# A change to a kernel

A Trainium2 kernel in Tile for eight cores. Each change is traced through the code before it is run; then its result is given, and at the end why.

## The inputs

From the reference program:

~~~python
kernel_name = 'mk_sandwich_d1_jaxref_r8_e312d3'
~~~

The reference program's inputs, by name, type and shape, before any split over the cores:

~~~text
L0_attn_x: bfloat16 [16, 256, 128]
L0_attn_W_qkv: bfloat16 [128, 384]
L0_attn_b_qkv: bfloat16 [384]
L0_attn_W_out: bfloat16 [128, 128]
L0_attn_b_out: bfloat16 [128]
L0_ffn_Wfc_s: bfloat16 [128, 512]
L0_ffn_bfc_s: bfloat16 [512]
L0_ffn_Wproj_s: bfloat16 [512, 128]
L0_ffn_bproj_s: bfloat16 [128]
L0_ffn_Wr: bfloat16 [128, 8]
L0_ffn_Wfc: bfloat16 [8, 128, 512]
L0_ffn_bfc: bfloat16 [8, 512]
L0_ffn_Wproj: bfloat16 [8, 512, 128]
L0_ffn_bproj: bfloat16 [8, 128]
~~~

## The kernel

This version passes the check below.

~~~python
import math
import concourse.bass as bass
import concourse.tile as tile
from concourse import mybir
from concourse.ap import dram_disjoint_views
from concourse.kernels.custom_comms.operand import get_peer_info
from concourse.libnrt import PhysicalAddress, logical_to_physical_core_id
F32 = mybir.dt.float32
F16 = mybir.dt.float16
BF16 = mybir.dt.bfloat16
U32 = mybir.dt.uint32
ALU = mybir.AluOpType
ACT = mybir.ActivationFunctionType
P = 128
D = 128
NB = 2
NT = 4
H = 16
NE = 8
C = 4
HID = C * P
SCALE = 8 ** -0.5
CH = 64
EPS_HI = 134 * 2.0 ** -27
def input_shard_spec():
    return {"L0_attn_x": (("core_a", "core_b", "hbm"), None, None)}
def kernel(tc, ins, outs):
    nc = tc.nc
    out = outs[0]
    x = ins["L0_attn_x"]
    with (
        tc.sbuf_pool(name="const", bufs=1) as cp,
        tc.sbuf_pool(name="wts", bufs=1) as wp,
        tc.sbuf_pool(name="act", bufs=1) as ap,
        tc.sbuf_pool(name="work", bufs=3) as wk,
        tc.psum_pool(name="ph", bufs=2) as ph,
        tc.psum_pool(name="pa", bufs=2) as pa,
        tc.psum_pool(name="py", bufs=2) as py,
    ):
        nc.scalar.preload_act_table_set("natural_log_exp_and_others")
        x_sb = ap.tile([P, NB, 2, D], BF16, name="x_sb")
        xr = x[:, :, :].rearrange("b (p j) d -> b p j d", j=2)
        wqkv = wp.tile([P, 3 * D], BF16, name="wqkv")
        brow = wp.tile([P, 3 * D], BF16, name="brow")
        borow = wp.tile([P, D], BF16, name="borow")
        nc.sync.dma_start(out=x_sb[:, 0, :, :], in_=xr[0])
        for s, eng in enumerate((nc.scalar, nc.sync)):
            eng.dma_start(out=x_sb[64 * s:64 * s + 64, 1, :, :], in_=x[1].rearrange("(i q s) d -> s q i d", i=2, s=2)[s])
        nc.scalar.dma_start(out=wqkv[:], in_=ins["L0_attn_W_qkv"][:, :])
        def zero(t, eng=None):
            (eng or nc.vector).memset(t.bitcast(F32), 0.0)
        zero(brow[:])
        nc.sync.dma_start(out=brow[0:1, :], in_=ins["L0_attn_b_qkv"][None, :])
        onesr = cp.tile([P, P], F16, name="onesr")
        zero(onesr[:])
        nc.vector.memset(onesr[0:1, :], 1.0)
        nc.vector.memset(onesr[64:65, :], 1.0)
        epsd = cp.tile([P, H * 2], BF16, name="epsd")
        zero(epsd[:], nc.gpsimd)
        nc.gpsimd.memset(epsd[0:1, :], EPS_HI)
        nc.gpsimd.memset(epsd[64:65, :], 1e-6 - EPS_HI)
        ident = cp.tile([P, P], F16, name="ident")
        zero(ident[:])
        hblk = cp.tile([P, H], F32, name="hblk")
        nc.vector.memset(hblk[:], 1.0)
        mask01 = cp.tile([P, NB, CH], F16, name="mask01")
        negm = cp.tile([P, NB, CH], BF16, name="negm")
        zero(negm[:])
        zero(borow[:], nc.gpsimd)
        zrow = cp.tile([1, HID], BF16, name="zrow")
        zero(zrow[:], nc.gpsimd)
        wout = wp.tile([P, D], BF16, name="wout")
        nc.sync.dma_start(out=wout[:], in_=ins["L0_attn_W_out"][:, :])
        nc.sync.dma_start(out=borow[0:1, :], in_=ins["L0_attn_b_out"][None, :])
        wrr = wp.tile([P, 2, NE], BF16, name="wrr")
        nc.sync.dma_start(out=wrr[:, 0, :], in_=ins["L0_ffn_Wr"][:, :])
        nc.sync.dma_start(out=wrr[:, 1, :], in_=ins["L0_ffn_Wr"][P - 1:P, :].broadcast_to([P, NE]))
        wraw = wp.tile([P, 9, HID], BF16, name="wraw")
        wlast = wp.tile([P, 9, HID], BF16, name="wlast")
        wfc = [wp.tile([P, HID], F16, name=f"wfc{e}") for e in range(9)]
        wpj = wp.tile([P, 9, C, D], BF16, name="wpj")
        bpj = wp.tile([P, D], BF16, name="bpj")
        zero(bpj[:], nc.gpsimd)
        L = P - 1
        nc.sync.dma_start(out=wlast[L:P, :, :], in_=zrow[:].unsqueeze(1).broadcast_to([1, 9, HID]))
        nc.sync.dma_start(out=wraw[L:P, 1:9, :], in_=ins["L0_ffn_bfc"][None, :, :])
        nc.sync.dma_start(out=wraw[L:P, 0, :], in_=ins["L0_ffn_bfc_s"][None, :])
        for lo, hi in ((0, 2), (2, 5), (5, 8)):
            n = hi - lo
            nc.sync.dma_start(out=wraw[0:L, lo + 1:hi + 1, :], in_=ins["L0_ffn_Wfc"][lo:hi, 0:L, :].rearrange("e k h -> k e h"))
            nc.sync.dma_start(out=wlast[0:L, lo + 1:hi + 1, :],
                              in_=ins["L0_ffn_Wfc"][lo:hi, L:P, :].rearrange("e k h -> k e h").broadcast_to([L, n, HID]))
            nc.sync.dma_start(out=wpj[:, lo + 1:hi + 1, :, :],
                              in_=ins["L0_ffn_Wproj"][lo:hi, :, :].rearrange("e (p c) d -> p e c d", c=C))
        nc.sync.dma_start(out=wraw[0:L, 0, :], in_=ins["L0_ffn_Wfc_s"][0:L, :])
        nc.sync.dma_start(out=wlast[0:L, 0, :], in_=ins["L0_ffn_Wfc_s"][L:P, :].broadcast_to([L, HID]))
        nc.sync.dma_start(out=wpj[:, 0, :, :], in_=ins["L0_ffn_Wproj_s"][:, :].rearrange("(p c) d -> p c d", c=C))
        nc.sync.dma_start(out=bpj[1:9, :], in_=ins["L0_ffn_bproj"][:, :])
        nc.sync.dma_start(out=bpj[0:1, :], in_=ins["L0_ffn_bproj_s"][None, :])
        nc.gpsimd.affine_select(out=ident[:], in_=ident[:], compare_op=ALU.not_equal, fill=1.0, base=0,
                                pattern=[[-1, P]], channel_multiplier=1)
        epsc = cp.tile([P, 1], F32, name="epsc")
        nc.gpsimd.memset(epsc[:], 1e-5)
        lnc = cp.tile([P, 1], F32, name="lnc")
        nc.gpsimd.memset(lnc[:], math.log(2.0 / D))
        for c in range(2):
            sl = slice(c * CH, (c + 1) * CH)
            nc.gpsimd.affine_select(out=negm[sl, 0, :], in_=negm[sl, 0, :], compare_op=ALU.is_ge, fill=-1.0e30, base=0,
                                    pattern=[[1, CH]], channel_multiplier=-1)
        nc.gpsimd.affine_select(out=hblk[:], in_=hblk[:], compare_op=ALU.is_ge, fill=0.0, base=0,
                                pattern=[[-8, H]], channel_multiplier=1)
        nc.gpsimd.affine_select(out=hblk[:], in_=hblk[:], compare_op=ALU.is_ge, fill=0.0, base=7,
                                pattern=[[8, H]], channel_multiplier=-1)
        hsel = cp.tile([P, 4], F32, name="hsel")
        identb = cp.tile([P, P], BF16, name="identb")
        vflat = [ap.tile([P, 2 * H * 2 * 9], F16, name=f"vblk{b}") for b in range(NB)]
        vblk = [v[:].rearrange("p (i h c e) -> p i h c e", i=2, h=H, c=2) for v in vflat]
        for b in range(NB):
            zero(vflat[b][:])
            for c in range(2):
                nc.gpsimd.memset(vblk[b][c * CH:(c + 1) * CH, :, :, c, 8:9], 1.0)
        iota8 = cp.tile([P, NE], F32, name="iota8")
        nc.gpsimd.iota(iota8[:], pattern=[[1, NE]], base=0, channel_multiplier=0,
                       allow_small_or_imprecise_dtypes=True)
        pm = cp.tile([P, 2, 2], F32, name="pm")
        nc.vector.memset(pm[:, 0, :], 0.5)
        nc.vector.memset(pm[:, 1, :], -0.5)
        neghalf = cp.tile([P, NT], F32, name="neghalf")
        nc.gpsimd.memset(neghalf[:], -0.5)
        gate = [ap.tile([P, 2, 9], F32, name=f"gate{b}") for b in range(NB)]
        gh = [ap.tile([P, 2, P], F16, name=f"gh{b}") for b in range(NB)]
        for b in range(NB):
            nc.gpsimd.memset(gate[b][:], 1.0)
            zero(gh[b][:], nc.gpsimd)
        wqs = cp.tile([P, D], F16, name="wqs")
        bqs = cp.tile([P, D], F16, name="bqs")
        nc.gpsimd.tensor_scalar(out=bqs[:], in0=brow[:, 0:D], scalar1=SCALE, scalar2=0.0, op0=ALU.mult, op1=ALU.add)
        nc.gpsimd.tensor_scalar(out=wqs[:], in0=wqkv[:, 0:D], scalar1=SCALE, scalar2=0.0, op0=ALU.mult, op1=ALU.add)
        for c in range(4):
            mv = negm[32 * c:32 * c + 32, 1, :].rearrange("p (s q) -> p s q", s=2)
            nc.gpsimd.affine_select(out=mv, in_=mv, compare_op=ALU.is_ge, fill=-1.0e30, base=-(c % 2),
                                    pattern=[[1, 2], [2, CH // 2]], channel_multiplier=-2)
        def rsqrt_pool(dst, var):
            ve = wk.tile([P, 2], F32, name="ve")
            n = var.shape[1]
            nc.vector.tensor_scalar(out=ve[:, 0:n], in0=var, scalar1=1e-5, scalar2=None, op0=ALU.add)
            nc.gpsimd.tensor_tensor(out=dst, in0=ve[:, 0:n], in1=neghalf[:, 0:n], op=ALU.pow)
        def rsqrt_act(dst, var):
            n = var.shape[1]
            lnv = wk.tile([P, 2], F32, name="lnv")
            nc.scalar.activation(lnv[:, 0:n], var, ACT.Ln, bias=epsc[:])
            nc.scalar.activation(dst, lnv[:, 0:n], ACT.Exp, scale=-0.5)
        x1 = [[ap.tile([P, D], F32, name=f"x1_{b}{i}") for i in range(2)] for b in range(NB)]
        xf = [[ap.tile([P, D], F16, name=f"xf{b}{i}") for i in range(2)] for b in range(NB)]
        for b in range(NB):
            for i in range(2):
                nc.gpsimd.memset(xf[b][i][:, D - 1:D], 1.0)
        xfT = [ap.tile([P, 2 * P], F16, name=f"xfT{b}") for b in range(NB)]
        acc = [[ap.tile([P, D], F32, name=f"acc{b}{i}") for i in range(2)] for b in range(NB)]
        accB = [ap.tile([P, D], F32, name=f"accB{i}") for i in range(2)]
        accBh = [ap.tile([P, D], F16, name=f"accBh{i}") for i in range(2)]
        out0 = ap.tile([P, 2, D], BF16, name="out0")
        out1 = [ap.tile([P, D], BF16, name=f"out1{i}") for i in range(2)]
        wr = wp.tile([P, NE], F16, name="wr")
        S = [dict() for _ in range(NB)]
        def gather(cc, sem, dst, src):
            for arm in tc.SwitchCoreId([mybir.EngineType.Pool]):
                rank = arm.logical % 8
                first = arm.logical - rank
                at = [PhysicalAddress.from_phys(logical_to_physical_core_id(first + r, arm.node_id_4), node_id=arm.node_id_4)
                      for r in range(8)]
                to = get_peer_info(at[rank], at[0])
                for s in range(2):
                    cc.remote_dma(dst[:, rank, s * D:(s + 1) * D], src[64 * s:64 * s + 64, :], remote_sem=sem, pid=to.peer_pid,
                                  routing_id=to.peer_routing_id, dma_engine_mask=to.peer_dma_mask)
                if rank == 0:
                    cc.wait_entry_barrier(synchronizes=[dst[:]])
                    arrivals = sum(bin(get_peer_info(at[r], at[0]).peer_dma_mask).count("1") for r in range(8))
                    cc.wait_inc(sem, 2 * arrivals, acquire=[dst[:]])
        hgs = {}
        ones2 = onesr[:].unsqueeze(1).broadcast_to([P, 2, P])
        def warm(n, pool, tag):
            w = pool.tile([P, 4, P], F32, name=tag)
            for _ in range(n):
                nc.tensor.matmul(w[:], lhsT=onesr[:], rhs=onesr[:].unsqueeze(1).broadcast_to([P, 4, P]), start=True, stop=True)
        def warm_s(b, n):
            for _ in range(n):
                nc.tensor.matmul(S[b]["ko"][:, 288:512], lhsT=onesr[:], rhs=ones2[:, :, 0:112], start=False, stop=True, skip_group_check=True)
        def warm_o(b, n):
            for _ in range(n):
                nc.tensor.matmul(S[b]["ko"][:, 0:256], lhsT=onesr[:], rhs=ones2, start=True, stop=True, skip_group_check=True)
        def ln1_bn(b, i):
            if i == 0:
                S[b]["mv"] = wk.tile([P, 2, 2], F32, name="mv")
                S[b]["rs"] = wk.tile([P, 2], F32, name="rs")
                S[b]["st1"] = [wk.tile([P, 6], F32, name="st", bufs=8) for _ in range(2)]
            nc.vector.bn_stats(out=S[b]["st1"][i][:], in_=x_sb[:, b, i, :])
        def ln1_fin(b):
            for i in range(2):
                nc.vector.bn_aggr(out=S[b]["mv"][:, i, :], in_=S[b]["st1"][i][:])
            rsqrt_act(S[b]["rs"][:], S[b]["mv"][:, :, 1])
        def ln1_apply(b):
            mv, rs = S[b]["mv"], S[b]["rs"]
            xn = wk.tile([P, 2, D], F16, name="xn", bufs=2)
            if b == 0:
                S[1]["tp2"] = S[0]["tp2"] = pa.tile([P, NB, 2, P], F16, name="a")
            tp = S[b]["tp2"][:, b, :, :]
            for i in range(2):
                nc.vector.tensor_scalar(out=xn[:, i, :], in0=x_sb[:, b, i, :], scalar1=mv[:, i, 0:1], scalar2=rs[:, i:i + 1],
                                        op0=ALU.subtract, op1=ALU.mult)
                nc.tensor.transpose(tp[:, i, :], xn[:, i, :], ident[:])
            S[b]["tp"] = tp
        def xnt(b, copy):
            xnT = wk.tile([P, 256], F16, name="xnT", bufs=2)
            if b == 0:
                copy(xnT[:].rearrange("k (p j) -> k j p", j=2), S[b]["tp"])
            else:
                copy(xnT[:].rearrange("k (j c s q) -> k j s c q", j=2, c=2, s=2),
                     S[b]["tp"].rearrange("k j (s c q) -> k j s c q", c=2, s=2))
            S[b]["xnT"] = xnT
        def q_bias(b, q_ps, k_ps, one_bank):
            nc.tensor.matmul(k_ps, lhsT=brow[:, D:2 * D], rhs=ones2, start=True, stop=False, skip_group_check=True)
            nc.tensor.matmul(q_ps, lhsT=bqs[:], rhs=ones2, start=not one_bank, stop=False, skip_group_check=True)
            S[b]["qk"] = [q_ps, k_ps]
        def v_bias(b, v_ps):
            nc.tensor.matmul(v_ps[:], lhsT=onesr[:], rhs=brow[:, 2 * D:3 * D].unsqueeze(1).broadcast_to([P, 2, D]),
                             start=True, stop=False, skip_group_check=True)
            S[b]["v"] = v_ps
        def qk(b):
            xnT, qk_ps = S[b]["xnT"], S[b]["qk"]
            nc.tensor.matmul(qk_ps[0], lhsT=wqs[:], rhs=xnT[:], start=False, stop=True, skip_group_check=True)
            nc.tensor.matmul(qk_ps[1], lhsT=wqkv[:, D:2 * D], rhs=xnT[:], start=False, stop=True, skip_group_check=True)
        def expj(b, j):
            ee = wk.tile([P, 256], F16, name="eej", bufs=2)
            nc.scalar.activation(ee[:], S[b]["qk"][j], ACT.Exp)
            S[b].setdefault("ee", {})[j] = ee[:]
        def expf(b, both):
            ee = wk.tile([P, 2, 256], F16, name="ee", bufs=1)
            nc.scalar.activation(ee[:], both, ACT.Exp)
            S[b]["ee"] = [ee[:, j, :] for j in range(2)]
            S[b]["eef"] = ee[:]
        def vmm(b):
            xnT, v_ps = S[b]["xnT"], S[b]["v"]
            for i in range(2):
                nc.tensor.matmul(v_ps[:, i, :], lhsT=xnT[:, i * P:(i + 1) * P], rhs=wqkv[:, 2 * D:3 * D],
                                 start=False, stop=True, skip_group_check=True)
        def vev(b, c, copy):
            sl = slice(c * CH, (c + 1) * CH)
            copy(vblk[b][sl, :, :, c, 0:8], S[b]["v"][sl, :, :].rearrange("p i (h e) -> p i h e", h=H))
        def ee_min(ee):
            nc.vector.tensor_scalar(out=ee, in0=ee, scalar1=1.0, scalar2=1e-4, op0=ALU.min, op1=ALU.add)
        def feat(b, j):
            nm = "qk"[j] + "T"
            dst = ap.tile([P, 256], F16, name=f"{nm}{b}")
            S[b][nm] = dst
            nc.vector.scalar_tensor_tensor(out=dst[:], in0=S[b]["qk"][j], scalar=1.0001, in1=S[b]["ee"][j],
                                           op0=ALU.add, op1=ALU.max)
        def qx_new(b):
            S[b]["qx"] = ap.tile([P, 4, 256], F16, name=f"qx{b}")
        def qxa(b, j):
            nc.scalar.activation(S[b]["qx"][:, j, :], S[b]["qT"][:], ACT.Copy, scale=hsel[:, j:j + 1])
        def qxv(b, j, eng=None):
            (eng or nc.vector).tensor_scalar(out=S[b]["qx"][:, j, :], in0=S[b]["qT"][:], scalar1=hsel[:, j:j + 1], scalar2=None, op0=ALU.mult)
        def kt(b, pool, tag):
            ko = pool.tile([P, 512], F32, name=tag)
            S[b]["ko"] = ko
            S[b]["o"] = ko[:, 0:288].rearrange("p (h c e) -> p h c e", h=H, c=2)
            ktp = ko[:, 384:512].bitcast(F16).rearrange("p (i n) -> p i n", i=2)
            for i in range(2):
                nc.tensor.transpose(ktp[:, i, :], S[b]["kT"][:, i * P:(i + 1) * P], ident[:])
            S[b]["ktp"] = ktp
        def ktev(b):
            ktok = ap.tile([P, 2, P], F16, name=f"ktok{b}")
            nc.vector.tensor_copy(ktok[:], S[b]["ktp"])
            S[b]["ktok"] = ktok
        def sc_new(b):
            s0 = ph.tile([P, 2, 2, 4, CH], F32, name="h")
            s1 = ph.tile([P, 2, 2, 4, CH], F32, name="h")
            at = [s0[:, 0, :, :, :], s0[:, 1, :, :, :], s1[:, 0, :, :, :], s1[:, 1, :, :, :]]
            S[b]["s"] = {r: at[n] for n, r in enumerate(((0, 1, 2, 3), (1, 2, 3, 0))[b])}
            S[b]["PT"] = [wk.tile([P, 2, 4, CH], F16, name=f"PT{r}", bufs=2) for r in range(4)]
        def sc_mask(b, rs=(2, 3, 1)):
            for r in rs:
                nc.tensor.matmul(S[b]["s"][r], lhsT=identb[:], rhs=negm[:, b, :].unsqueeze(1).broadcast_to([P, 8, CH]), start=True, stop=False, skip_group_check=True)
        def sc(b):
            kT, qx, sps = S[b]["kT"], S[b]["qx"], S[b]["s"]
            for i in range(2):
                for c in range(2):
                    for r in range(4):
                        t0 = i * P + c * CH
                        nc.tensor.matmul(sps[r][c * CH:(c + 1) * CH, i, :, :],
                                         lhsT=kT[32 * r:32 * r + 32, t0:t0 + CH],
                                         rhs=qx[32 * r:32 * r + 32, :, t0:t0 + CH],
                                         start=(r == 0 and i == 0), stop=(i == 1), skip_group_check=True)
        def relu_r(b, r):
            nc.scalar.activation(S[b]["PT"][r][:], S[b]["s"][r], ACT.Relu)
        def relu_i(b, r, i):
            nc.scalar.activation(S[b]["PT"][r][:, i, :, :], S[b]["s"][r][:, i, :, :], ACT.Relu)
        def maskv(b):
            nc.vector.tensor_tensor(out=S[b]["PT"][0][:], in0=S[b]["s"][0],
                                    in1=mask01[:, b, :].unsqueeze(1).unsqueeze(1).broadcast_to([P, 2, 4, CH]), op=ALU.mult)
        def states(b):
            ktok = S[b]["ktok"]
            st_ps = py.tile([P, 3, H, 9], F32, name="y")
            plan = [(0, 0, 0), (1, 0, 0), (2, 0, 0), (2, 1, 0), (1, 0, 1), (2, 0, 1)]
            for n, (g, i, c) in enumerate(plan):
                sl = slice(0, CH) if c == 0 else slice(0, P)
                nc.tensor.matmul(st_ps[:, g, :, :], lhsT=ktok[sl, i, :], rhs=vblk[b][sl, i, :, c, :],
                                 start=(n == 0), stop=(n == len(plan) - 1), skip_group_check=True)
            S[b]["st"] = st_ps
        def stm(b):
            t = wk.tile([P, 3, H, 9], F16, name="stm")
            nc.vector.tensor_tensor(out=t[:], in0=S[b]["st"][:],
                                    in1=hblk[:].unsqueeze(1).unsqueeze(3).broadcast_to([P, 3, H, 9]), op=ALU.mult)
            S[b]["stm"] = t
        def ao(b, groups):
            PT, o_ps = S[b]["PT"], S[b]["o"]
            for r in groups:
                for h in range(4):
                    for i in range(2):
                        nc.tensor.matmul(o_ps[i * CH:(i + 1) * CH, 4 * r + h, :, :], lhsT=PT[r][:, i, h, :],
                                         rhs=vblk[b][:, i, 4 * r + h, :, :], start=False, stop=False, skip_group_check=True)
        def ao_eps(b):
            nc.tensor.matmul(S[b]["o"][:, :, :, 8], lhsT=onesr[:], rhs=epsd[:].rearrange("p (h c) -> p h c", c=2), start=True,
                             stop=False, skip_group_check=True)
        def ao_states(b):
            qT, st, o_ps = S[b]["qT"], S[b]["stm"], S[b]["o"]
            for i in range(2):
                for c in range(2):
                    g = 2 * i + c
                    if g == 0:
                        continue
                    nc.tensor.matmul(o_ps[i * CH:(i + 1) * CH, :, c, :], lhsT=qT[:, g * CH:(g + 1) * CH], rhs=st[:, g - 1, :, :],
                                     start=False, stop=(c == 1), skip_group_check=True)
        def nrm1(b):
            S[b]["rec"] = wk.tile([P, H, 2], F32, name="rec")
            nc.vector.reciprocal(out=S[b]["rec"][:], in_=S[b]["o"][:, :, :, 8])
        def nrm2(b):
            o_sb = wk.tile([P, 2, H, 8], F16, name="o_sb")
            nc.vector.tensor_tensor(out=o_sb[:].rearrange("p c h e -> p h c e"), in0=S[b]["o"][:, :, :, 0:8],
                                    in1=S[b]["rec"][:].unsqueeze(3).broadcast_to([P, H, 2, 8]), op=ALU.mult)
            S[b]["osb"] = o_sb
        def tpo(b):
            o_sb = S[b]["osb"]
            tp = S[b]["ktp"]
            for c in range(2):
                nc.tensor.transpose(tp[:, c, :], o_sb[:, c, :, :].rearrange("p h e -> p (h e)"), ident[:])
            S[b]["tpo"] = tp
        def yp_bias(b):
            y_ps = pa.tile([P, 2, D], F32, name="a")
            nc.tensor.matmul(y_ps[:], lhsT=onesr[:], rhs=borow[:].unsqueeze(1).broadcast_to([P, 2, D]), start=True, stop=False,
                             skip_group_check=True)
            S[b]["yp"] = y_ps
        def ot(b, copy):
            oT = wk.tile([P, 2 * P], F16, name="oT")
            if b == 0:
                copy(oT[:].rearrange("p (i c q) -> p c i q", i=2, c=2), S[b]["tpo"].rearrange("p c (i q) -> p c i q", i=2))
            else:
                copy(oT[:].rearrange("p (i c q) -> p c i q", i=4, c=2), S[b]["tpo"].rearrange("p c (i q) -> p c i q", i=4))
            S[b]["oT"] = oT
        def wo(b):
            oT, y_ps = S[b]["oT"], S[b]["yp"]
            oTj = oT[:].rearrange("p (n j) -> p j n" if b == 0 else "p (j n) -> p j n", j=2)
            for i in range(2):
                nc.tensor.matmul(y_ps[:, i, :], lhsT=oTj[:, i, :], rhs=wout[:], start=False, stop=True, skip_group_check=True)
        def pair(b, m, r):
            mv = wk.tile([P, 2, 2], F32, name="mvp", bufs=4)
            rs = wk.tile([P, 2], F32, name="rsp", bufs=4)
            S[b][m] = [mv[:, i, :] for i in range(2)]
            S[b][m + "t"] = mv
            S[b][r] = [rs[:, i:i + 1] for i in range(2)]
            S[b][r + "t"] = rs
            return mv, rs
        lnp = {}
        def ln_bn(b, m, i, src):
            if i == 0:
                lnp[b, m] = [wk.tile([P, 6], F32, name="st", bufs=8) for _ in range(2)]
            nc.vector.bn_stats(out=lnp[b, m][i][:], in_=src)
        def ln_fin(b, m, r, rsqrt):
            mv, rs = pair(b, m, r)
            for i in range(2):
                nc.vector.bn_aggr(out=mv[:, i, :], in_=lnp[b, m][i][:])
            rsqrt(rs[:], mv[:, :, 1])
        def ln_joint(b, src, m, r, rsqrt=rsqrt_pool):
            for i in range(2):
                ln_bn(b, m, i, src(i))
            ln_fin(b, m, r, rsqrt)
        def vx_eps(b):
            S[b]["vxe"] = ap.tile([P, 2], F32, name=f"vxe{b}")
            nc.vector.tensor_scalar(out=S[b]["vxe"][:], in0=S[b]["mv"][:, :, 1], scalar1=1e-5, scalar2=None, op0=ALU.add)
        def cov(b, i):
            if i == 0:
                S[b]["cov"] = wk.tile([P, 2], F32, name="cov")
            junk = wk.tile([P, D], F32, name="prod", bufs=2)
            nc.vector.scalar_tensor_tensor(out=junk[:], in0=x_sb[:, b, i, :], scalar=S[b]["mv"][:, i, 0:1],
                                           in1=S[b]["yp"][:, i, :], op0=ALU.subtract, op1=ALU.mult,
                                           accum_out=S[b]["cov"][:, i:i + 1])
        def rsqrt_act2(dst, var):
            lnv = wk.tile([P, 2], F32, name="lnv")
            nc.scalar.activation(lnv[:], var, ACT.Ln, bias=epsc[:])
            nc.scalar.activation(dst, lnv[:], ACT.Exp, scale=-0.5)
            S[0]["rs2"] = wk.tile([P, 2], F32, name="rs2", bufs=1)
            nc.scalar.activation(S[0]["rs2"][:], lnv[:], ACT.Exp, scale=-0.5, bias=lnc[:])
        def vy_half(b):
            S[b]["vy"] = wk.tile([P, 2], F32, name="vy")
            nc.vector.tensor_scalar(out=S[b]["vy"][:], in0=S[b]["mvbt"][:, :, 1], scalar1=D / 2.0, scalar2=None, op0=ALU.mult)
        def tt(eng, name, in0, in1, op):
            t = wk.tile([P, 2], F32, name=name)
            eng.tensor_tensor(out=t[:], in0=in0, in1=in1, op=op)
            return t[:]
        def x1_w2(b):
            S[b]["w"] = wk.tile([P, 2], F32, name="xw")
            for i in range(2):
                nc.vector.scalar_tensor_tensor(out=S[b]["w"][:, i:i + 1], in0=S[b]["vy"][:, i:i + 1], scalar=S[b]["rb"][i],
                                               in1=S[b]["cov"][:, i:i + 1], op0=ALU.mult, op1=ALU.add)
        def cov2(b):
            S[b]["c2"] = wk.tile([P, 2], F32, name="c2")
            nc.vector.tensor_scalar(out=S[b]["c2"][:], in0=S[b]["cov"][:], scalar1=2.0 / D, scalar2=None, op0=ALU.mult)
        def x1_rs_act(b):
            S[b]["rc"], lnv = [], [wk.tile([P, 1], F32, name="lnv1") for _ in range(2)]
            for i in range(2):
                nc.scalar.activation(lnv[i][:], S[b]["w"][:, i:i + 1], ACT.Ln, bias=S[b]["vxe"][:, i:i + 1],
                                     scale=S[b]["rs2"][:, i:i + 1])
            for i in range(2):
                rc = wk.tile([P, 1], F32, name="rc1", bufs=4)
                nc.scalar.activation(rc[:], lnv[i][:], ACT.Exp, scale=-0.5)
                S[b]["rc"].append(rc[:])
        def x1_rs_pool(b):
            g, rs = nc.gpsimd, S[b]["rbt"][:]
            w = tt(g, "pw", tt(g, "pt", S[b]["mvbt"][:, :, 1], rs, ALU.mult), S[b]["c2"][:], ALU.add)
            ve = tt(g, "pv", tt(g, "pu", w, rs, ALU.mult), S[b]["vxe"][:], ALU.add)
            rc = wk.tile([P, 2], F32, name="rc2", bufs=1)
            g.tensor_tensor(out=rc[:], in0=ve, in1=neghalf[:, 0:2], op=ALU.pow)
            S[b]["rc"] = [rc[:, i:i + 1] for i in range(2)]
        def x1_cm(b):
            S[b]["cm"] = wk.tile([P, 2], F32, name="cm", bufs=2)
            nc.vector.tensor_tensor(out=S[b]["cm"][:], in0=S[b]["mvbt"][:, :, 0], in1=S[b]["rbt"][:], op=ALU.mult)
        def x1_mc(b):
            mc = tt(nc.vector, "mc", S[b]["cm"][:], S[b]["mv"][:, :, 0], ALU.add)
            S[b]["mc"] = [mc[:, i:i + 1] for i in range(2)]
        def x1_add(b, i):
            nc.vector.scalar_tensor_tensor(out=x1[b][i][:], in0=S[b]["yp"][:, i, :], scalar=S[b]["rb"][i],
                                           in1=x_sb[:, b, i, :], op0=ALU.mult, op1=ALU.add)
        def xf_apply(b, i):
            nc.vector.tensor_scalar(out=xf[b][i][:, 0:D - 1], in0=x1[b][i][:, 0:D - 1], scalar1=S[b]["mc"][i],
                                    scalar2=S[b]["rc"][i], op0=ALU.subtract, op1=ALU.mult)
        def xf_tr(b, i):
            if i == 0:
                S[b]["tpx"] = pa.tile([P, 2 * P], F16, name="a")
            nc.tensor.transpose(S[b]["tpx"][:, i * P:(i + 1) * P], xf[b][i][:], ident[:])
        def xf_ev(b, copy):
            copy(xfT[b][:], S[b]["tpx"][:])
        def xf_ev1(b, i, copy):
            copy(xfT[b][:, i * P:(i + 1) * P], S[b]["tpx"][i])
        def x1_fix(b):
            for i in range(2):
                nc.gpsimd.tensor_scalar(out=x1[b][i][:], in0=x1[b][i][:], scalar1=S[b]["cm"][:, i:i + 1], scalar2=0.0,
                                        op0=ALU.subtract, op1=ALU.add)
        def logits(b):
            lg = pa.tile([P, 2, NE], F32, name="a")
            for i in range(2):
                nc.tensor.matmul(lg[:, i, :], lhsT=xfT[b][:, i * P:(i + 1) * P], rhs=wr[:], start=True, stop=True)
            S[b]["lg"] = lg
        def route_max(b):
            S[b]["mx"] = wk.tile([P, 2, NE], F32, name="mx")
            for i in range(2):
                nc.vector.max(out=S[b]["mx"][:, i, :], in_=S[b]["lg"][:, i, :])
        def route_ix(b):
            S[b]["ix"] = wk.tile([P, 2, NE], U32, name="ix")
            for i in range(2):
                nc.vector.max_index(out=S[b]["ix"][:, i, :], in_max=S[b]["mx"][:, i, :], in_values=S[b]["lg"][:, i, :])
        def route_dd(b):
            S[b]["dd"] = wk.tile([P, 2], F32, name="dd")
            mx = S[b]["mx"]
            nc.vector.tensor_tensor(out=S[b]["dd"][:], in0=mx[:, :, 0], in1=mx[:, :, 1], op=ALU.subtract)
        def route_ixf(b):
            S[b]["ixf"] = wk.tile([P, 2, 2], F32, name="ixf")
            nc.vector.tensor_copy(S[b]["ixf"][:], S[b]["ix"][:, :, 0:2])
        def route1(b):
            route_max(b)
            route_ix(b)
            route_dd(b)
            route_ixf(b)
        def tanh(b):
            th = wk.tile([P, 2], F32, name="th")
            nc.scalar.activation(th[:], S[b]["dd"][:], ACT.Tanh, scale=0.5)
            S[b]["th"] = th
        def route2(b):
            ixf, th = S[b]["ixf"], S[b]["th"]
            oh = wk.tile([P, 2, 2, NE], F32, name="oh")
            nc.vector.tensor_tensor(out=oh[:], in0=iota8[:].unsqueeze(1).unsqueeze(1).broadcast_to([P, 2, 2, NE]),
                                    in1=ixf[:].rearrange("p i k -> p k i").unsqueeze(3).broadcast_to([P, 2, 2, NE]),
                                    op=ALU.is_equal)
            ab = wk.tile([P, 2, 2], F32, name="ab")
            nc.gpsimd.tensor_tensor(out=ab[:], in0=S[b]["th"][:].unsqueeze(1).broadcast_to([P, 2, 2]), in1=pm[:], op=ALU.mult)
            nc.gpsimd.tensor_scalar(out=ab[:], in0=ab[:], scalar1=0.5, scalar2=None, op0=ALU.add)
            nc.gpsimd.tensor_tensor(out=oh[:], in0=oh[:], in1=ab[:].unsqueeze(3).broadcast_to([P, 2, 2, NE]), op=ALU.mult)
            nc.gpsimd.tensor_tensor(out=gate[b][:, :, 1:9], in0=oh[:, 0, :, :], in1=oh[:, 1, :, :], op=ALU.add)
        gTs = {}
        def gate_h(b):
            nc.gpsimd.tensor_copy(gh[b][:, :, 0:9], gate[b][:])
        def gate_tr(b):
            S[b]["gtp"] = pa.tile([P, 2, P], F16, name="a")
            for i in range(2):
                nc.tensor.transpose(S[b]["gtp"][:, i, :], gh[b][:, i, :], ident[:])
        def gate_ev(b, copy):
            gTs[b] = wk.tile([P, 2, P], F16, name="gT", bufs=2)
            copy(gTs[b][:], S[b]["gtp"][:])
        def fc(n, parts=1):
            b, ((e0, i0), (e1, i1)) = units[n]
            h_ps = ph.tile([P, C, 256], F32, name="h")
            if e0 == e1:
                w = 256 // parts
                todo = [(e0, t, t, w) for t in range(0, 256, w)]
            else:
                todo = [(e0, 0, i0 * P, P), (e1, P, i1 * P, P)]
            for e, at, t, w in todo:
                for c in range(C):
                    wsl = wfc[e][:].rearrange("p (q c) -> p c q", c=C)[:, c, :]
                    nc.tensor.matmul(h_ps[:, c, at:at + w], lhsT=wsl, rhs=xfT[b][:, t:t + w], start=True, stop=True)
            hgs[n] = h_ps
        def act(n):
            hg = wk.tile([P, C, 256], F16, name="hg", bufs=7)
            nc.scalar.activation(hg[:], hgs[n][:], ACT.Gelu_apprx_tanh)
            hgs[n] = hg
        yps = {}
        def proj(n, halves=(0, 1), pool=None):
            b, parts = units[n]
            hg = hgs[n]
            y_ps = pa.tile([P, 2, D], F32, name="a") if pool is pa else py.tile([P, 2, D], F32, name="y")
            for k, s in enumerate(halves):
                e, i = parts[s]
                y = y_ps[:, k, :]
                if e == 0:
                    nc.tensor.matmul(y, lhsT=gTs[b][:, i, :], rhs=bpj[:], start=(k == 0), stop=False, skip_group_check=True)
                last = e == 0 and b == 1
                for c in range(C):
                    nc.tensor.matmul(y, lhsT=hg[:, c, s * P:(s + 1) * P], rhs=wpj[:, e, c, :],
                                     start=(e != 0 and c == 0 and k == 0), stop=(c == C - 1 and not last), skip_group_check=True)
                if last:
                    nc.tensor.matmul(y, lhsT=ident[:], rhs=accBh[i][:], start=False, stop=True, skip_group_check=True)
                yps[n, s] = y
        def accum(n, s):
            b, parts = units[n]
            e, i = parts[s]
            y, g, a = yps[n, s], gate[b][:, i, e:e + 1], acc[b][i][:]
            dst, first = a, e == 1
            if b == 1 and e:
                first = e <= 2
                if e % 2:
                    a = accB[i][:]
                    dst = accBh[i][:] if e == 7 else a
            if e == 0:
                nc.vector.tensor_tensor(out=dst, in0=y, in1=a, op=ALU.add)
            elif first:
                nc.vector.tensor_scalar(out=dst, in0=y, scalar1=g, scalar2=None, op0=ALU.mult)
            else:
                nc.vector.scalar_tensor_tensor(out=dst, in0=y, scalar=g, in1=a, op0=ALU.mult, op1=ALU.add)
        def f_center(b, i):
            nc.vector.tensor_scalar(out=acc[b][i][:], in0=acc[b][i][:], scalar1=S[b]["mvd"][i][:, 0:1], scalar2=None,
                                    op0=ALU.subtract)
        def f_out(b, i, dst):
            nc.vector.scalar_tensor_tensor(out=dst, in0=acc[b][i][:], scalar=S[b]["rd"][i], in1=x1[b][i][:], op0=ALU.mult,
                                           op1=ALU.add)
        fst = {}
        def f_out_pool(b, i, dst):
            nc.gpsimd.tensor_scalar(out=acc[b][i][:], in0=acc[b][i][:], scalar1=S[b]["mvd"][i][:, 0:1], scalar2=S[b]["rd"][i],
                                    op0=ALU.subtract, op1=ALU.mult)
            nc.gpsimd.tensor_tensor(out=dst, in0=acc[b][i][:], in1=x1[b][i][:], op=ALU.add)
        def f_stats(b, i):
            st = wk.tile([P, 6], F32, name="st", bufs=8)
            mv = wk.tile([P, 2], F32, name="mvc", bufs=4)
            nc.vector.bn_stats(out=st[:], in_=acc[b][i][:])
            nc.vector.bn_aggr(out=mv[:], in_=st[:])
            S[b].setdefault("mvd", {})[i] = mv[:]
        def f_rs(b, i, rsqrt):
            rd = wk.tile([P, 1], F32, name="rc", bufs=4)
            rsqrt(rd[:], S[b]["mvd"][i][:, 1:2])
            S[b].setdefault("rd", {})[i] = rd[:]
        def back_tables():
            nc.scalar.preload_act_table_set("sqrt_and_others")
        def switch_tables(rc):
            junk = wk.tile([P, 1], F32, name="junk")
            nc.scalar.activation(junk[:], rc, ACT.Gelu_apprx_tanh)
        every0 = ap.tile([P, 8, 2 * D], BF16, name="every0")
        every1 = [ap.tile([64, 8, 2 * D], BF16, name=f"every1{i}") for i in range(2)]
        for t in every1:
            nc.sync.dma_start(out=t[:].rearrange("p (n r) f -> p n (r f)", n=4), in_=x_sb[0:64, :, :, :].rearrange("p b i d -> p (b i d)").unsqueeze(1).broadcast_to([64, 4, HID]))
        views = dram_disjoint_views(out[:, :, :], 3)
        outb0 = views[0].rearrange("(r b) (p j) d -> b p r (j d)", b=NB, j=2)[0]
        outb1 = [views[1 + i].rearrange("(r b) (i q s) d -> b i q r (s d)", b=NB, i=2, s=2)[1][i] for i in range(2)]
        def store1(i):
            nc.sync.dma_start(out=outb1[i], in_=every1[i][:])
        units = [(0, ((e, 0), (e, 1))) for e in (1, 2, 3, 4, 5, 6, 7, 8, 0)]
        units += [(1, ((e, 0), (e + 1, 0))) for e in (1, 3, 5, 7)] + [(1, ((0, 0), (0, 1)))]
        units += [(1, ((e, 1), (e + 1, 1))) for e in (1, 3, 5, 7)]
        def wprep(e):
            nc.gpsimd.tensor_tensor(out=wfc[e][:], in0=wraw[:, e, :], in1=wlast[:, e, :], op=ALU.subtract)
        ET = mybir.EngineType
        with tc.manual_schedule(engines={ET.PE, ET.DVE, ET.Activation, ET.Pool}):
            V, A = nc.vector.tensor_copy, nc.scalar.copy
            warm(6, ph, "h")
            ln1_bn(0, 0)
            ln1_bn(0, 1)
            ln1_fin(0)
            ln1_bn(1, 0)
            sc_new(0)
            ln1_apply(0)
            ln1_bn(1, 1)
            ln1_fin(1)
            q_bias(0, *[S[0]["s"][r][:, 0, :, :].rearrange("p j q -> p (j q)") for r in (2, 0)], False)
            v0 = py.tile([P, 2, D], F32, name="y")
            v1 = pa.tile([P, 2, D], F32, name="a")
            xnt(0, V)
            nc.vector.tensor_copy(identb[:], ident[:])
            nc.vector.tensor_reduce(out=hsel[:], in_=hblk[:].rearrange("p (r j) -> p j r", r=4),
                                    axis=mybir.AxisListType.X, op=ALU.add)
            qk(0)
            v_bias(0, v0[:])
            v_bias(1, v1[:])
            sc_mask(0, (1,))
            expj(0, 0)
            expj(0, 1)
            ln1_apply(1)
            nc.vector.tensor_scalar(out=mask01[:], in0=negm[:], scalar1=-1.0, scalar2=None, op0=ALU.is_ge)
            vmm(0)
            xnt(1, A)
            qk1 = py.tile([P, 2, 256], F32, name="y")
            q_bias(1, qk1[:, 0, :], qk1[:, 1, :], True)
            ee_min(S[0]["ee"][0])
            feat(0, 0)
            qx_new(0)
            ee_min(S[0]["ee"][1])
            qxa(0, 0)
            qxv(0, 1, nc.gpsimd)
            wprep(1)
            qxv(0, 2)
            feat(0, 1)
            qxv(0, 3)
            qk(1)
            sc_mask(0, (2, 3))
            expf(1, qk1[:])
            vev(0, 0, V)
            vev(0, 1, A)
            kt(0, pa, "a")
            ao_eps(0)
            sc(0)
            ktev(0)
            ee_min(S[1]["eef"])
            relu_r(0, 2)
            maskv(0)
            relu_r(0, 3)
            relu_r(0, 1)
            states(0)
            feat(1, 0)
            qx_new(1)
            qxv(1, 3, nc.gpsimd)
            for e in range(2, 6):
                wprep(e)
            stm(0)
            vmm(1)
            qxv(1, 2)
            feat(1, 1)
            qxa(1, 0)
            qxa(1, 1)
            ao(0, (2, 0, 3))
            ao_states(0)
            ao(0, (1,))
            vev(1, 0, A)
            vev(1, 1, A)
            nrm1(0)
            nrm2(0)
            sc_new(1)
            sc_mask(1, (1, 2))
            kt(1, py, "y")
            sc_mask(1, (3,))
            ktev(1)
            vx_eps(0)
            vx_eps(1)
            tpo(0)
            ot(0, V)
            yp_bias(0)
            sc(1)
            wo(0)
            relu_r(1, 1)
            relu_r(1, 2)
            for i in range(2):
                ln_bn(0, "mvb", i, S[0]["yp"][:, i, :])
            ln_fin(0, "mvb", "rb", rsqrt_act2)
            relu_i(1, 3, 0)
            cov(0, 0)
            vy_half(0)
            cov(0, 1)
            x1_w2(0)
            x1_rs_act(0)
            x1_cm(0)
            x1_add(0, 0)
            x1_mc(0)
            x1_add(0, 1)
            relu_i(1, 3, 1)
            switch_tables(S[0]["rc"][1])
            states(1)
            ao_eps(1)
            warm_s(1, 6)
            ao(1, (1, 2))
            warm_s(1, 6)
            nc.vector.tensor_tensor(out=wr[:], in0=wrr[:, 0, :], in1=wrr[:, 1, :], op=ALU.subtract)
            xf_apply(0, 0)
            S[0]["tpx"] = [pa.tile([P, P], F16, name="a") for _ in range(2)]
            tpx = S[0]["tpx"]
            nc.tensor.transpose(tpx[0][:], xf[0][0][:], ident[:])
            xf_apply(0, 1)
            nc.tensor.transpose(tpx[1][:], xf[0][1][:], ident[:])
            xf_ev1(0, 0, V)
            xf_ev1(0, 1, V)
            for e in (6, 7):
                wprep(e)
            maskv(1)
            stm(1)
            fc(0, 2)
            act(0)
            logits(0)
            ao(1, (3,))
            yp_bias(1)
            fc(1)
            ao(1, (0,))
            ao_states(1)
            route_max(0)
            route_ix(0)
            route_dd(0)
            route_ixf(0)
            tanh(0)
            act(1)
            route2(0)
            nrm1(1)
            nrm2(1)
            wprep(8)
            wprep(0)
            mid = {
                1: lambda: wo(1),
                5: lambda: gate_tr(0),
                6: lambda: (xf_ev(1, A), gate_ev(0, A)),
                7: lambda: logits(1),
                8: lambda: tanh(1),
                10: lambda: (gate_tr(1), gate_ev(1, A)),
            }
            def accs(n, between=()):
                accum(n, 0)
                for f in between:
                    f()
                accum(n, 1)
            yp1 = lambda i: S[1]["yp"][:, i, :]
            dve = {
                0: lambda: (tpo(1), gate_h(0), ot(1, V), accs(0)),
                1: lambda: (ln_bn(1, "mvb", 0, yp1(0)), ln_bn(1, "mvb", 1, yp1(1)),
                            ln_fin(1, "mvb", "rb", rsqrt_pool), accs(1), cov(1, 0), cov(1, 1), cov2(1), x1_rs_pool(1)),
                2: lambda: (accs(2), x1_cm(1), x1_add(1, 0), x1_mc(1), x1_add(1, 1)),
                3: lambda: (accs(3), xf_apply(1, 0), xf_apply(1, 1), x1_fix(0), x1_fix(1)),
                7: lambda: (route1(1), accs(7)),
                8: lambda: (route2(1), accs(8)),
            }
            PIECES = 9
            todo = [(n, s) for n in range(PIECES, 18) for s in range(2) if (n, s) != (13, 1)] + [(13, 1)]
            after = {
                9: lambda: (gate_h(1), ln_bn(0, "mvd", 0, acc[0][0][:]), ln_bn(0, "mvd", 1, acc[0][1][:]),
                            ln_fin(0, "mvd", "rd", rsqrt_pool)),
                10: lambda: (f_center(0, 0), f_center(0, 1)),
                11: lambda: (f_out(0, 0, out0[:, 0, :]), f_out(0, 1, out0[:, 1, :])),
                13: lambda: (f_stats(1, 0), f_rs(1, 0, rsqrt_pool), f_out_pool(1, 0, out1[0][:])),
            }
            banks = [py, pa]
            def pieces(n, k):
                now, todo[:] = todo[:k], todo[k:]
                for m, s in now:
                    proj(m, (s,), banks[0])
                    banks.reverse()
                for m, s in now:
                    accum(m, s)
                if n in after:
                    after[n]()
            def slot(n):
                if n == 6:
                    xf_tr(1, 0)
                    xf_tr(1, 1)
                if n + 2 < 18:
                    fc(n + 2)
                if n in mid:
                    mid[n]()
                if n + 2 < 18:
                    act(n + 2)
                if n == 15:
                    back_tables()
                if n < PIECES:
                    proj(n)
                    dve[n]() if n in dve else accs(n)
                else:
                    pieces(n, 1 if n in (12, 14) else 2)
            for n in range(12):
                slot(n)
            with tc.collective(replica_groups=[list(range(8))], shared_outs=[every0[:], every1[0][:], every1[1][:]], sems=3) as cc:
                cc.remote_dma_broadcast_einops(every0[:], out0[:].rearrange("p t d -> p (t d)"), remote_sem=cc.sems[0],
                                               repeat="R p f -> S p R f")
                cc.wait_inc(cc.sems[0], 16, acquire=[every0[:]])
                nc.sync.dma_start(out=outb0, in_=every0[:])
                for n in range(12, 16):
                    slot(n)
                gather(cc, cc.sems[1], every1[0], out1[0])
                store1(0)
                while todo:
                    pieces(16, 2)
                f_stats(1, 1)
                sd = wk.tile([P, 1], F32, name="sd")
                rd = wk.tile([P, 1], F32, name="rc", bufs=4)
                nc.scalar.activation(sd[:], S[1]["mvd"][1][:, 1:2], ACT.Sqrt, bias=epsc[:])
                f_center(1, 1)
                nc.vector.reciprocal(out=rd[:], in_=sd[:])
                S[1]["rd"][1] = rd[:]
                f_out(1, 1, out1[1][:])
                gather(cc, cc.sems[2], every1[1], out1[1])
                store1(1)
~~~

## The check

Each version is built for the chip and then run in the instruction-level simulator with its race detector on. The run must end, and the outputs must be finite and agree with the reference within bounds. A version can fail by a data race, a semaphore race, a deadlock, NaN or inf, wrong values, a read of memory that it has not written, or a refusal by the build. The simulator fills memory that was never written with NaN and refuses most reads of bytes that still belong to an earlier tile. Tile gives a tile its slot at its first write; tiles of one tag take their slots in the order in which the code first writes them, while other ready work may be reordered; a deadlock over slots is found when the kernel is built.

## Change 1, to the kernel above

~~~diff
--- before.py
+++ after.py
@@ -158,6 +158,7 @@
         xfT = [ap.tile([P, 2 * P], F16, name=f"xfT{b}") for b in range(NB)]
         acc = [[ap.tile([P, D], F32, name=f"acc{b}{i}") for i in range(2)] for b in range(NB)]
         accB = [ap.tile([P, D], F32, name=f"accB{i}") for i in range(2)]
+        accAh = ap.tile([P, D], F16, name="accAh")
         accBh = [ap.tile([P, D], F16, name=f"accBh{i}") for i in range(2)]
         out0 = ap.tile([P, 2, D], BF16, name="out0")
         out1 = [ap.tile([P, D], BF16, name=f"out1{i}") for i in range(2)]
@@ -538,7 +539,9 @@
                     nc.tensor.matmul(y, lhsT=hg[:, c, s * P:(s + 1) * P], rhs=wpj[:, e, c, :],
                                      start=(e != 0 and c == 0 and k == 0), stop=(c == C - 1 and not last), skip_group_check=True)
                 if last:
-                    nc.tensor.matmul(y, lhsT=ident[:], rhs=accBh[i][:], start=False, stop=True, skip_group_check=True)
+                    halves_h = [accBh[i]] + ([accAh] if i == 1 else [])
+                    for k, t in enumerate(halves_h):
+                        nc.tensor.matmul(y, lhsT=ident[:], rhs=t[:], start=False, stop=(k == len(halves_h) - 1), skip_group_check=True)
                 yps[n, s] = y
         def accum(n, s):
             b, parts = units[n]
@@ -550,14 +553,18 @@
                 if e % 2:
                     a = accB[i][:]
                     dst = accBh[i][:] if e == 7 else a
+                elif e == 8 and i == 1:
+                    dst = accAh[:]
+            if e == 0 and (b, i) == (1, 1):
+                return
             if e == 0:
                 nc.vector.tensor_tensor(out=dst, in0=y, in1=a, op=ALU.add)
             elif first:
                 nc.vector.tensor_scalar(out=dst, in0=y, scalar1=g, scalar2=None, op0=ALU.mult)
             else:
                 nc.vector.scalar_tensor_tensor(out=dst, in0=y, scalar=g, in1=a, op0=ALU.mult, op1=ALU.add)
-        def f_center(b, i):
-            nc.vector.tensor_scalar(out=acc[b][i][:], in0=acc[b][i][:], scalar1=S[b]["mvd"][i][:, 0:1], scalar2=None,
+        def f_center(b, i, a=None):
+            nc.vector.tensor_scalar(out=acc[b][i][:], in0=acc[b][i][:] if a is None else a, scalar1=S[b]["mvd"][i][:, 0:1], scalar2=None,
                                     op0=ALU.subtract)
         def f_out(b, i, dst):
             nc.vector.scalar_tensor_tensor(out=dst, in0=acc[b][i][:], scalar=S[b]["rd"][i], in1=x1[b][i][:], op0=ALU.mult,
@@ -567,10 +574,10 @@
             nc.gpsimd.tensor_scalar(out=acc[b][i][:], in0=acc[b][i][:], scalar1=S[b]["mvd"][i][:, 0:1], scalar2=S[b]["rd"][i],
                                     op0=ALU.subtract, op1=ALU.mult)
             nc.gpsimd.tensor_tensor(out=dst, in0=acc[b][i][:], in1=x1[b][i][:], op=ALU.add)
-        def f_stats(b, i):
+        def f_stats(b, i, a=None):
             st = wk.tile([P, 6], F32, name="st", bufs=8)
             mv = wk.tile([P, 2], F32, name="mvc", bufs=4)
-            nc.vector.bn_stats(out=st[:], in_=acc[b][i][:])
+            nc.vector.bn_stats(out=st[:], in_=acc[b][i][:] if a is None else a)
             nc.vector.bn_aggr(out=mv[:], in_=st[:])
             S[b].setdefault("mvd", {})[i] = mv[:]
         def f_rs(b, i, rsqrt):
@@ -774,7 +781,6 @@
                 for m, s in now:
                     proj(m, (s,), banks[0])
                     banks.reverse()
-                for m, s in now:
                     accum(m, s)
                 if n in after:
                     after[n]()
@@ -808,11 +814,11 @@
                 store1(0)
                 while todo:
                     pieces(16, 2)
-                f_stats(1, 1)
+                f_stats(1, 1, yps[13, 1])
                 sd = wk.tile([P, 1], F32, name="sd")
                 rd = wk.tile([P, 1], F32, name="rc", bufs=4)
                 nc.scalar.activation(sd[:], S[1]["mvd"][1][:, 1:2], ACT.Sqrt, bias=epsc[:])
-                f_center(1, 1)
+                f_center(1, 1, yps[13, 1])
                 nc.vector.reciprocal(out=rd[:], in_=sd[:])
                 S[1]["rd"][1] = rd[:]
                 f_out(1, 1, out1[1][:])
~~~

### Trace

1. The hunks, in order.
 - Hunk 1 adds `accAh`, one [128, 128] F16 tile in pool `act` (bufs=1), 256 bytes per partition.
 - Hunk 2, in `proj`, turns the single identity matmul of a `last` piece into a loop over `halves_h`: `accBh[i]`, plus `accAh` when `i == 1`. The loop reuses the name `k`.
 - Hunk 3, in `accum`, sends (b=1, e=8, i=1) to `accAh`, returns early for (e=0, b=1, i=1), and gives `f_center` an optional source.
 - Hunk 4 gives `f_stats` an optional source.
 - Hunk 5, in `pieces`, merges the two loops: proj, accum, proj, accum.
 - Hunk 6 passes `yps[13, 1]` (PSUM) to `f_stats` and `f_center`.

2. The order of pieces must be known first. Units 9 to 12 carry half i=0 for experts (1,2), (3,4), (5,6), (7,8). Unit 13 is `((0, 0), (0, 1))`. Units 14 to 17 carry i=1 for the same expert pairs. `todo` has 18 entries: (9,0), (9,1), ..., (12,1), (13,0), (14,0), ..., (17,1), (13,1). Slots 9, 10 and 11 take two each. Slot 12 takes (12,0), slot 13 takes (12,1) and (13,0), slot 14 takes (14,0), and slot 15 takes (14,1) and (15,0). That is 12 entries. The while loop then takes (15,1)+(16,0), (16,1)+(17,0), (17,1)+(13,1). The total is 18, so nothing is left over or taken twice.

3. Is `accAh` written before `proj(13, (1,))` reads it? Its writer is `accum(17, 1)`: units[17] is ((7,1),(8,1)), so e=8, i=1, b=1, and `elif e == 8 and i == 1` hangs on `if e % 2` inside `if b == 1 and e`. The last trip holds exactly (17,1) and (13,1). Under the old two loops, both projections would have been written ahead of that accumulate, and the read would have met unwritten bytes. With `accum(m, s)` now inside the first loop, the program order is proj(17,1), accum(17,1), proj(13,1). Tile derives the read-after-write dependency from that order. The read is covered.

4. `accBh[1]` is written by accum(17,0), e=7, in the trip before. `accBh[0]` is written by accum(12,0) in slot 12, and proj(13,0) reads it in slot 13. For i=0 `halves_h` has one member, so the matmul has `stop=True` as before.

5. Could the merged loop reorder an engine or close a wait cycle? Under `manual_schedule` the PE sequence is still proj, proj and the DVE sequence still accum, accum; only their interleaving in the text changes. At the last trip PE reaches the `accAh` matmul and waits for DVE's accum(17,1), which waits for PE's proj(17,1), earlier on PE. DVE's remaining predecessors are accumulates of still earlier pieces and the work of `after`, all written earlier. The chain runs backwards only.

6. PSUM slots. `banks` starts as [py, pa] and reverses after each piece; entry 0 is py, so entry 17, (13,1), is pa. The previous pa pieces are entries 15, (17,0), and 13, (16,0). With bufs=2, entry 17 reuses the slot of (16,0), whose only reader, accum(16,0), lies one trip before. Does anything reuse the slot of (13,1) before `f_center` reads it? No `pa` or `py` tile is allocated after it, so the bytes still belong to it. Banks: ph takes 4 (two tiles of 4096 bytes), pa 2, py 2, giving 8, unchanged.

7. The accumulation group of (13,1): `y = y_ps[:, 0, :]`. The gate-bias matmul has `start=(k == 0)`, true. Four wpj matmuls follow with start false (e is 0) and stop false (`last`). Then come identity times `accBh[1]` with stop false and identity times `accAh` with stop true. One group stands in its bank, and the Trainium skill's PSUM page says a matmul without the first flag adds where the written bit is set; the opening matmul set it for all 128 columns. Does the shadowed `k` do harm? `y` and the start flags use `k` before the inner loop, and the outer `enumerate` assigns it afresh. After the loop only `yps[n, s] = y` runs. The shadowing is harmless.

8. The sum for i=1. Odd experts: e=1 sets `accB[1]`, 3 and 5 add to it, and 7 writes `accBh[1]`. Even experts: e=2 sets `acc[1][1]`, 4 and 6 add, and 8 computes y*g + acc into `accAh`, with `a` still `acc[1][1][:]`. The PSUM total is shared expert + bias + odd + even, each once. The early return therefore skips an addition already made in PSUM. For (13,0), i=0, the return does not fire, and `acc[1][0]` still receives y + a before `after[13]` reads it.

9. Is rounding the even sum to F16 a danger? It keeps 11 significant bits, the odd sum already has the same treatment, and the output tile `out1` is BF16. The added error is below the output rounding unless normalisation magnifies it; this sum has no evident cancellation beyond that of the odd half.

10. Operands. `bn_stats` with a PSUM F32 input appears already with `S[b]["yp"][:, i, :]`. `f_center` takes one PSUM tensor and an SBUF pointer scalar and writes SBUF; the skill's PSUM page allows VectorE one PSUM tensor input. The accumulate into F16 writes SBUF, where narrow elements carry no whole-word rule. The identity matmul has F16 on both sides.

11. The tail: `f_stats(1, 1, yps[13, 1])` fills `mvd[1]`, ScalarE takes the Sqrt from SBUF, and `f_center` writes `acc[1][1]` in full. The old contents were last read by accum(17,1), earlier on DVE. `f_out` then reads the centred values, and `rd` is written before it. The PSUM reads wait for the stop matmul by tracked dependency, so no PE write meets them in that bank.

12. Space grows by 256 bytes beside roughly 40 KiB of weights, 32 KiB of activations and work tiles led by `hg` (14 KiB); this is far below 208 KiB.

13. Weighing: no step left a fault standing. The riskiest new access is PE's read of `accAh` in the same trip as its write, closed by `accum(m, s)` standing directly after `proj` in the merged loop. The residual doubt is the F16 rounding of the even sum. The forecast is that the version passes.

Verdict before the run: it passes the check (chance of passing: 93 in 100).

### Result

The version passed the check.

## Why change 1 passed

A near version read memory that it had not written, or went out of bounds:

~~~text
concourse.bass_interp.WorkerFailure: Worker process crashed during simulation: 1 (exit code 1), 2 (exit code 1), 3 (exit code 1), 4 (exit code 1), 5 (exit code 1), 6 (exit code 1), 7 (exit code 1), 8 (exit code 1)
Worker 1 raised RuntimeError: Attempt to read data for sbuf tensor accAh_257 (id: 63) accessed memory that's uninitialized
(The other workers' errors are in this exception's `raised`, and on stderr.)
~~~

From that version to this one:

~~~diff
--- before.py
+++ after.py
@@ -782,5 +782,4 @@
                     proj(m, (s,), banks[0])
                     banks.reverse()
-                for m, s in now:
                     accum(m, s)
                 if n in after:
~~~

The riskiest new access is the identity matmul that reads `accAh` for piece (13,1). Its only writer is `accum(17, 1)`, where `elif e == 8 and i == 1` sets `dst = accAh[:]`.

Entries (17,1) and (13,1) are the last two of the 18 in `todo`, so the same `pieces(16, 2)` call takes both. `accum(m, s)` now stands in the loop that calls `proj(m, (s,), banks[0])`. The code order is therefore proj(17,1), accum(17,1), proj(13,1), and the read has a written producer to depend on.

The near version still has the second `for m, s in now:`. There both projections precede both accumulates, so proj(13,1) reads the tile before any write. Its message names `accAh_257` as uninitialized, and the only difference between the two versions is that removed line.

`accBh[1]` did not need the merge: accum(17,0) writes it in the preceding call. The rest holds as well. One accumulation group sums bias, shared expert, odd half and even half, and the early `return` for (e, b, i) = (0, 1, 1) skips an addition already made in PSUM. The deciding rule, that a plain matmul's read of a tile needs an earlier write in code order, comes from the code and the message.

On a chip. No chip run of this version is shown, and a pass in the simulator leaves that open.

The trace in hindsight. The forecast was right. Step 3 decided it: the merged loop puts accum(17,1) before the read of `accAh`, and it also predicted that two loops would read unwritten bytes, which the near run shows.

Step 6 is false in "accum(16,0), lies one trip before". The last three trips are (15,1)+(16,0), (16,1)+(17,0) and (17,1)+(13,1), so accum(16,0) lies two trips before the last. The slot conclusion stands.

The pass settles, for the check's bounds, step 9's doubt about rounding the even sum to F16.

To carry over. When a value moves from a vector add into a PE accumulation within a batched project-then-accumulate loop, list which pieces share a batch and check that the new operand's writer comes before the matmul that reads it.
